# Perceiver-style latent update: cross-attention, recurrence, quantised feed-forwards, memory attention and state space

A Trainium2 kernel in raw Bass, and a series of changes to it. Each change is traced through the code, then its result is given.

The kernel takes 512 latents of width 512 through six stages, s0 to s5, and adds each stage's output to the resident tile X. Every engine runs its own stream of stage functions: SP loads, PE multiplies into the eight PSUM banks, ACT and DVE evacuate and transform, and Pool splits context chunks, scales weights and reduces over partitions. Most buffers are views at fixed byte offsets of one arena, so the same bytes serve several stages. Nothing is scheduled automatically: counting semaphores and wait_ge thresholds order the accesses of different engines, some semaphores are primed by Pool so that early passes do not stall, and mark semaphores such as pool_marks count named events. The weight pieces of s2 arrive in four FRAW slots and are transposed into FW, from which the up, gate and down matmuls read.

## The inputs

The reference program's inputs, by name, type and shape:

~~~text
x: float32 [1, 512, 512]
ctx_1024: float32 [1, 8192, 512]
mask_S2_ik0: int32 [8192]
L0_xattn_qkv_w: float32 [1536, 512]
L0_xattn_proj_w: float32 [512, 512]
L0_xattn_proj_b: float32 [512]
L0_attn_sin: float32 [2048, 32]
L0_attn_cos: float32 [2048, 32]
L0_attn_decay: float32 [16, 2, 1]
L0_attn_Wq: float32 [512, 512]
L0_attn_Wv: float32 [512, 512]
L0_attn_Wo: float32 [512, 512]
L0_attn_Wg: float32 [512, 512]
L0_attn_ln_g: float32 [512]
L0_attn_ln_b: float32 [512]
L0_ffn_w_gate: float32 [1536, 512]
L0_ffn_w_up: float32 [1536, 512]
L0_ffn_w_down: float32 [512, 1536]
L1_xattn_Wq: float32 [512, 512]
L1_xattn_Wkv: float32 [64, 512]
L1_xattn_Wc: float32 [512, 512]
L1_attn_W_in: float32 [2320, 512]
L1_attn_conv_w: float32 [1280, 4]
L1_attn_conv_b: float32 [1280]
L1_attn_dt_bias: float32 [16]
L1_attn_A_log: float32 [16]
L1_attn_D: float32 [16]
L1_attn_norm_w: float32 [1024]
L1_attn_W_out: float32 [512, 1024]
L1_ffn_w1: float32 [2048, 512]
L1_ffn_conv_w: float32 [2048, 1, 3]
L1_ffn_conv_b: float32 [2048]
L1_ffn_w2: float32 [512, 2048]
~~~

## The kernel

This version passes the check below. Parts that the changes do not touch are left out, as marked.

~~~python
from contextlib import ExitStack
import concourse.bass as bass
from concourse import mybir
F32 = mybir.dt.float32
F16 = mybir.dt.float16
BF16 = mybir.dt.bfloat16
I32 = mybir.dt.int32
U32 = mybir.dt.uint32
ALU = mybir.AluOpType
ACT = mybir.ActivationFunctionType
AX = mybir.AxisListType
RMAX = bass.bass_isa.ReduceOp.max
RADD = bass.bass_isa.ReduceOp.add
P = 128
D = 512
DT = D // P
N = 512
NT = N // P
M = 8192
MT = M // P
CH = 4
NCH = MT // CH
PAIRS = NCH // 2
EPS = 1e-5
ROUND = 12582912.0
FF0 = 1536
F0T = FF0 // P
QB = 32
ATT_H = 16
DH = D // ATT_H
SSM_H = 16
SSM_P = 64
SSM_I = SSM_H * SSM_P
SSM_N = 128
CONV = SSM_I + 2 * SSM_N
CVT = CONV // P
IT = SSM_I // P
PROJ = 2 * SSM_I + 2 * SSM_N + SSM_H
FF1 = 2048
F1T = FF1 // P
NEG = -1e30
Q_SCALE = float(D // 8) ** -0.5
def layout(v, np):
    def arr(name):
        return np.asarray(v[name])
    def blocks32(w):
        o, i = w.shape
        return w.reshape(o // QB, QB, i // P, P // QB, QB).transpose(3, 1, 2, 0, 4).reshape(P, (i // P) * o)
    def columns(x):
        return x.reshape(-1, P).T
# ... lines 51 to 54 left out
    out = {
# ... lines 56 to 68 left out
        "Wk1T": np.tile(wkv[:DH].T, (1, P // DH)), "Wv1T": wkv[DH:].T,
# ... lines 70 to 80 left out
def perceiver_kernel(nc, a, out):
    ctx = ExitStack()
    with ctx:
        def sb(name, shape, dt):
            return ctx.enter_context(nc.sbuf_tensor(name, shape, dt))
        def sem(name):
            return ctx.enter_context(nc.semaphore(name))
        X = sb("X", [P, NT, D], F32)
        XN = sb("XN", [P, NT, D], F32)
        XT = sb("XT", [P, DT, N], F32)
        IDENT = sb("IDENT", [P, P], F32)
        ONES = sb("ONES", [P, P], F32)
        MEANW = sb("MEANW", [P, P], F32)
        UPPER = sb("UPPER", [P, P], F32)
        IDENTB = sb("IDENTB", [P, P], BF16)
        FUTUREB = sb("FUTUREB", [P, P], BF16)
        ZROW = sb("ZROW", [1, D], F16)
        MASKI = sb("MASKI", [P, MT], I32)
        MASK = sb("MASK", [P, MT], F32)
        W_RECIP = sb("W_RECIP", [P, 8], F32)
        W_MEAN = sb("W_MEAN", [P, 2], F32)
        MASKC = sb("MASKC", [P, 2, CH], F32)
        EPSC = sb("EPSC", [P, 1], F32)
        STATS = sb("STATS", [P, NT, 6], F32)
        MV = sb("MV", [P, NT, 2], F32)
        STD = sb("STD", [P, NT], F32)
        RSTD = sb("RSTD", [P, NT], F32)
        COLS = sb("COLS", [P, 64], F32)
        SM = sb("SM", [P, 64], F32)
        arena = sb("arena", [P, 178 * 256], F32)
        PS = ctx.enter_context(nc.psum_tensor("PS", [P, 8, 512], F32))
        def view(at, shape, dt=F32):
            size = 2 if dt in (F16, BF16) else 4
            n = 1
            for s in shape:
                n *= s
            v = arena[:, at // 4:(at + n * size) // 4]
            if dt != F32:
                v = v.bitcast(dt)
            if len(shape) == 1:
                return v
            if len(shape) == 2:
                return v.rearrange("p (a b) -> p a b", a=shape[0])
            return v.rearrange("p (a b c) -> p a b c", a=shape[0], b=shape[1])
        K = 1024
        def marks(*names):
            return {name: n + 1 for n, name in enumerate(names)}
        PE_MARK = marks("s0_close", "s0_den", "s1_mean", "s1_var", "s4_dt_psum", "s5_row_psum", "s5_col_psum")
        DVE_MARK = marks("s0_mask", "s1_rstd", "w_scale", "s3_memidx", "s4_dtb", "s4_dta", "s5_xinv", "s5_row", "s5_amb2")
        ACT_MARK = marks("s1_std", "s4_softplus", "s4_rms")
        POOL_MARK = marks("s0_primed", "const_ready", "s1_wall", "s3_primed", "s3_iota", "s4_pad", "s5_pad", "s5_amb")
# ... lines 132 to 154 left out
        def settle(eng):
            eng.sem_inc(settled, 1)
# ... lines 157 to 175 left out
        def layernorm_act(act, stage):
            act.wait_ge(ln_var, NT * (stage + 1))
            act.activation(STD[:, :], MV[:, :, 1], ACT.Sqrt, bias=EPSC[:, 0:1]).then_inc(ln_std, 1)
        def transpose_x_pe(pe, stage):
            pe.wait_ge(ln_xn, NT * (stage + 1))
            for c in range(DT):
                for t in range(NT):
                    ins = pe.transpose(PS[:, c, t * P:(t + 1) * P], XN[:, t, c * P:(c + 1) * P], IDENT[:, :])
                ins.then_inc(xt_psum, 1)
        def transpose_x_act(act, stage):
            for c in range(DT):
                act.wait_ge(xt_psum, DT * stage + c + 1)
                act.copy(XT[:, c, :], PS[:, c, :]).then_inc(xt_ready, 1)
        class Order:
            def __init__(self, eng, s):
                self.eng, self.s, self.n = eng, s, 0
            def add(self, n):
                self.n += n
            def __call__(self, ins):
                self.n += 1
                ins.then_inc(self.s, 1)
                self.eng.wait_ge(self.s, self.n)
            def note(self, ins):
                self.n += 1
                ins.then_inc(self.s, 1)
            def wait(self):
                self.eng.wait_ge(self.s, self.n)
        ST = view(0, [MT, N])
        CR = view(128 * K, [2, CH, 512])
        CHI = view(144 * K, [2, CH, 512], F16)
        CLO = view(152 * K, [2, CH, 512], F16)
        QHI = view(160 * K, [DT, N], F16)
        QLO = view(164 * K, [DT, N], F16)
        PHI = view(160 * K, [CH, N], F16)
        PLO = view(172 * K, [CH, N], F16)
        PSUMS = view(164 * K, [N])
        RUNMAX = view(168 * K, [N])
        COLMAX = view(170 * K, [N])
        WQ = view(0, [DT, D])
        WK = view(8 * K, [DT, D])
        WQK = view(16 * K, [DT, D])
        WVT = XN
        PROJT = XT
        O = view(0, [NT, D])
        Z = view(8 * K, [DT, D])
        BIAS = view(16 * K, [D])
# ... lines 222 to 248 left out
        BANKS = 8
        AHEAD_SPLIT = 2
        AHEAD_TILES = CH + 1
        AHEAD_BANK = BANKS
        def s0_sp(sp):
            sp.dma_start(WQ, a["wq0"].rearrange("(t p) c -> p t c", p=P)).then_inc(w_in[0], 16)
            sp.dma_start(WK, a["wk0"].rearrange("(t p) c -> p t c", p=P)).then_inc(w_in[0], 16)
# ... lines 256 to 290 left out
            pool.sem_inc(s0_lo, AHEAD_SPLIT)
            for s in (s0_scores, s0_c_hi, s0_c_lo, s0_pv):
                pool.sem_inc(s, AHEAD_TILES)
            pool.sem_inc(s0_copied, AHEAD_BANK)
            pool.sem_inc(pool_marks, 1)
            pool.sem_inc(pool_marks, 1)
        def s0_pool(pool, link):
            with pool.Fori(0, PAIRS) as i:
                for b in range(2):
                    c = i * 2 + b
                    pool.wait_ge(s0_chunk[b], i * 16 + 16)
                    pool.wait_ge(s0_scores, c * CH + 1)
                    settle(pool)
                    pool.tensor_scalar(CHI[:, b], CR[:, b], 1.0, 0.0, ALU.mult, ALU.add).then_inc(s0_hi, 1)
                    pool.wait_ge(s0_hi, c + 1 + AHEAD_SPLIT)
                    pool.tensor_tensor(CLO[:, b], CR[:, b], CHI[:, b], ALU.subtract).then_inc(s0_lo, 1)
            pool.wait_ge(s0_max, MT + 1)
            link(pool.partition_all_reduce(COLMAX, RUNMAX, P, RMAX))
            pool.wait_ge(s0_copied, MT + AHEAD_BANK)
            pool.wait_ge(dve_marks, DVE_MARK["s0_mask"])
            with pool.Fori(0, PAIRS) as i:
                for b in range(2):
                    c = i * 2 + b
                    for j in range(CH):
                        pool.tensor_tensor(ST[:, c * CH + j, :], ST[:, c * CH + j, :], COLMAX,
                                           ALU.subtract).then_inc(s0_shift, 1)
                        if j == 0:
                            pool.wait_ge(s0_row[b], i * 16 + 16)
                            pool.wait_ge(s0_maskc, c + 1)
                            pool.wait_ge(s0_pv, c * CH + 1)
                            settle(pool)
                        pool.tensor_scalar(CHI[:, b, j, :], CR[:, b, j, :], MASKC[:, b, j:j + 1], 0.0,
                                           ALU.mult, ALU.add).then_inc(s0_c_hi, 1)
        def s0_act(act, link):
            layernorm_act(act, 0)
            for c in range(DT):
                act.wait_ge(s0_wqk_psum, c + 1)
                act.copy(WQK[:, c, :], PS[:, 4 + c, :]).then_inc(s0_wqk, 1)
            transpose_x_act(act, 0)
            for c in range(DT):
                act.wait_ge(s0_q_psum, c + 1)
                act.activation(QHI[:, c, :], PS[:, c, :], ACT.Copy, scale=Q_SCALE).then_inc(s0_q_hi, 1)
            with act.Fori(0, PAIRS) as i:
                for b in range(2):
                    for j in range(CH):
                        k = (i * 2 + b) * CH + j
                        act.wait_ge(s0_scores, k + 1 + AHEAD_TILES)
                        act.activation(ST[:, k, :], PS[:, b * CH + j, :], ACT.Copy).then_inc(s0_copied, 1)
            with act.Fori(0, PAIRS) as i:
                for b in range(2):
                    c = i * 2 + b
                    for j in range(CH):
                        k = c * CH + j
                        act.wait_ge(s0_shift, k + 1)
                        act.activation(ST[:, k, :], ST[:, k, :], ACT.Exp).then_inc(s0_exp, 1)
                        act.wait_ge(s0_exp, k + 1)
                        act.wait_ge(s0_pv, k + 2)
                        settle(act)
                        act.copy(PHI[:, j, :], ST[:, k, :]).then_inc(s0_p_hi, 1)
            for c in range(DT):
                act.wait_ge(s0_z_psum, c + 1)
                act.copy(Z[:, c, :], PS[:, 4 + c, :]).then_inc(s0_z, 1)
                if c:
                    add_round(act, c - 1)
        def s0_dve(dve, link):
            layernorm_dve(dve, 0, link)
            dve.wait_ge(mask_in, 16)
            dve.tensor_scalar(MASK[:, :], MASKI[:, :], 0.0, None, ALU.not_equal).then_inc(dve_marks, 1)
            for c in range(DT):
                dve.wait_ge(s0_q_hi, c + 1)
# ... lines 361 to 393 left out
            for t in range(NT):
                dve.tensor_scalar(O[:, t, :], PS[:, t, :], COLS[:, t:t + 1], None, ALU.mult).then_inc(s0_o, 1)
            for p in range(4):
                requantise(dve, link, p)
# ... lines 398 to 400 left out
            for t in range(NT):
                dve.wait_ge(out_psum, t + 1)
                dve.tensor_tensor(X[:, t, :], PS[:, t, :], X[:, t, :], ALU.add).then_inc(x_done, 1)
        def s0_pe(pe):
            pe.wait_ge(w_in[0], 32)
            for c in range(DT):
# ... lines 407 to 473 left out
        RW = view(18 * K, [4, DT, D])
        STATE = view(50 * K, [DT, N])
        SQ = STATE
        Y = view(58 * K, [DT, N])
        GATE = view(66 * K, [DT, N])
        RSTDB = view(74 * K, [N])
        WABS = view(0, [2, 2048])
        LAM, LNG, LNB = SM[:, 0:DT], SM[:, DT:2 * DT], SM[:, 2 * DT:3 * DT]
# ... lines 482 to 489 left out
        def s1_loads(sp):
            for n, name in enumerate(("WvT", "WqT", "WgT", "WoT")):
                sp.dma_start(RW[:, n], a[name].rearrange("(t p) c -> p t c", p=P)).then_inc(w_in[1], 16)
            for dst, name in ((LAM, "lam"), (LNG, "lng"), (LNB, "lnb")):
                sp.dma_start(dst, a[name]).then_inc(w_in[1], 16)
        def s1_pool(pool, link):
            scale_pieces(pool, 0, 10)
            pool.wait_ge(s1_abs, 8)
            pool.partition_all_reduce(COLS[:, 56:64], COLS[:, 48:56], P, RADD).then_inc(pool_marks, 1)
        def s1_act(act, link):
            act.wait_ge(x_done, NT * 1)
            for r in range(2):
# ... lines 502 to 521 left out
            act.activation(RSTDB, PS[:, 5, :], ACT.Sqrt, bias=EPSC[:, 0:1]).then_inc(act_marks, 1)
        def s1_dve(dve, link):
            layernorm_dve(dve, 1, link)
            requantise(dve, link, 4)
# ... lines 526 to 554 left out
            for t in range(NT):
                dve.wait_ge(out_psum, NT * 1 + t + 1)
                dve.tensor_tensor(X[:, t, :], PS[:, t, :], X[:, t, :], ALU.add).then_inc(x_done, 1)
        def s1_pe(pe):
            transpose_x_pe(pe, 1)
            pe.wait_ge(xt_ready, DT * 2)
# ... lines 561 to 584 left out
                ins.then_inc(out_psum, 1)
        UP = view(0, [F0T, N])
        GT = view(24 * K, [F0T, N])
        SG = view(48 * K, [F0T, N])
        PIECE = FF0
        PIECES = 3 * F0T * D // PIECE
        FRAW = view(76 * K, [4, PIECE])
        NBLK = PIECE // QB
        BSC = view(100 * K, [PIECES, NBLK])
        BRC = view(102 * K + 512, [PIECES, NBLK])
        FW = view(106 * K, [3, F0T * D])
        FWP = view(106 * K, [PIECES, PIECE])
        UPW = FW[:, 0].rearrange("p (t o) -> p t o", t=DT)
        GTW = FW[:, 1].rearrange("p (t o) -> p t o", t=DT)
        DNW = FW[:, 2].rearrange("p (t o) -> p t o", t=F0T)
        TILE_MAG = view(105 * K, [2, F0T])
        SLICES = 3
        PER = F0T // SLICES
        AM = COLS[:, 8:13]
        AR = COLS[:, 16:21]
        SC = COLS[:, 24:29]
        RC = COLS[:, 32:37]
        s2_raw = [sem(f"s2_raw{i}") for i in range(4)]
        s2_brc = sem("s2_brc")
        s2_scaled = sem("s2_scaled")
        s2_rounded = sem("s2_rounded")
# ... lines 611 to 627 left out
        def s2_loads(sp):
            for p in range(PIECES):
                if p >= 4:
                    sp.wait_ge(s2_w, p - 3)
                sp.dma_start(FRAW[:, p % 4, :], a["ffnB"][p]).then_inc(s2_raw[p % 4], 16)
        def requantise(dve, link, p):
# ... lines 634 to 639 left out
            if p >= 2:
# ... lines 641 to 646 left out
                dve.transpose(FWP[:, p, :], FRAW[:, p % 4, :]).then_inc(s2_w, 1)
        def scale_pieces(pool, start, end):
            for p in range(start, end):
                w = FRAW[:, p % 4, :].rearrange("p (k s) -> p k s", s=QB)
                pool.wait_ge(s2_brc, p + 1)
                pool.tensor_tensor(w, w, BRC[:, p, :].unsqueeze(2).to_broadcast([P, NBLK, QB]),
                                   ALU.mult).then_inc(s2_scaled, 1)
        def add_round(act, p):
            act.wait_ge(s2_scaled, p + 1)
            act.activation(FRAW[:, p % 4, :], FRAW[:, p % 4, :], ACT.Copy, bias=ROUND).then_inc(s2_rounded, 1)
        def tiles(v, k):
            return v[:, k * PER:(k + 1) * PER, :]
        def s2_pool(pool, link):
            for n in range(3):
                if n == 1:
                    scale_pieces(pool, 10, PIECES)
                pool.wait_ge(s2_mag, n + 1)
                pool.partition_all_reduce(AR[:, n:n + 1], AM[:, n:n + 1], P, RMAX).then_inc(s2_all, 1)
            pool.wait_ge(s2_scale, 3)
            for k in range(SLICES):
                link(pool.tensor_scalar(tiles(UP, k), tiles(UP, k), RC[:, 2:3], ROUND, ALU.mult, ALU.add))
                pool.tensor_scalar(tiles(UP, k), tiles(UP, k), -ROUND, SC[:, 2:3], ALU.add, ALU.mult).then_inc(s2_up_q, 1)
            for n in range(3, 5):
                pool.wait_ge(s2_mag, n + 1)
                pool.partition_all_reduce(AR[:, n:n + 1], AM[:, n:n + 1], P, RMAX).then_inc(s2_all, 1)
        def s2_act(act, link):
            layernorm_act(act, 2)
            transpose_x_act(act, 2)
            for g in range(F0T):
                act.wait_ge(s2_up_psum, g + 1)
                act.copy(UP[:, g, :], PS[:, (2 * g) % 8, :]).then_inc(s2_up, 1)
                if g % 2 == 0 and g < 8:
                    add_round(act, 8 + g // 2)
            act.wait_ge(s2_scale, 2)
            for k in range(SLICES):
                act.activation(tiles(GT, k), tiles(GT, k), ACT.Copy, scale=RC[:, 1:2], bias=ROUND).then_inc(s2_gt_r, 1)
            for k in range(SLICES):
                act.wait_ge(s2_gt_q, k + 1)
                act.activation(tiles(SG, k), tiles(GT, k), ACT.Sigmoid).then_inc(s2_sg, 1)
            for k in range(SLICES):
                act.wait_ge(s2_sg, k + 1)
                act.activation(tiles(SG, k), tiles(SG, k), ACT.Copy, scale=65536.0, bias=ROUND).then_inc(s2_sg_r, 1)
            act.wait_ge(s2_scale, 4)
            for k in range(SLICES):
                act.activation(tiles(GT, k), tiles(GT, k), ACT.Copy, scale=RC[:, 3:4], bias=ROUND).then_inc(s2_p_r, 1)
            act.wait_ge(s2_scale, 5)
            for k in range(SLICES):
                act.activation(tiles(GT, k), tiles(GT, k), ACT.Copy, scale=RC[:, 4:5], bias=ROUND).then_inc(s2_h_r, 1)
        def s2_dve(dve, link):
            def scale_of(n, last=None):
                dve.wait_ge(s2_all, n + 1)
                if last is not None:
                    link(dve.tensor_scalar(AR[:, n:n + 1], AR[:, n:n + 1], SC[:, last:last + 1], None, ALU.mult))
                link(dve.tensor_scalar(SC[:, n:n + 1], AR[:, n:n + 1], 1.0 / 32767.0, 1e-12, ALU.mult, ALU.max))
                if last is None:
                    dve.reciprocal(RC[:, n:n + 1], SC[:, n:n + 1]).then_inc(s2_scale, 1)
                else:
                    link(dve.reciprocal(RC[:, n:n + 1], SC[:, n:n + 1]))
                    dve.tensor_scalar(RC[:, n:n + 1], RC[:, n:n + 1], SC[:, last:last + 1], None,
                                      ALU.mult).then_inc(s2_scale, 1)
                dve.wait_ge(s2_scale, n + 1)
            def magnitude(n, v):
                dve.tensor_reduce(AM[:, n:n + 1], v, AX.XY, ALU.max, apply_absolute_value=True).then_inc(s2_mag, 1)
            layernorm_dve(dve, 2, link, finish=False)
            link.wait()
# ... lines 712 to 714 left out
            for t in range(NT):
                dve.tensor_scalar(XN[:, t, :], XN[:, t, :], ROUND, SC[:, 0:1], ALU.subtract, ALU.mult).then_inc(ln_xn, 1)
            def tile_magnitudes(g):
                dve.wait_ge(s2_gt, g + 1)
                dve.tensor_reduce(TILE_MAG[:, 0, g:g + 1], GT[:, g, :], AX.X, ALU.max,
                                  apply_absolute_value=True).then_inc(s2_tmag, 1)
                dve.wait_ge(s2_up, g + 1)
                dve.tensor_reduce(TILE_MAG[:, 1, g:g + 1], UP[:, g, :], AX.X, ALU.max,
                                  apply_absolute_value=True).then_inc(s2_tmag, 1)
            for g in range(F0T):
                dve.wait_ge(s2_gt_psum, g + 1)
                dve.tensor_copy(GT[:, g, :], PS[:, (2 * g + 1) % 8, :]).then_inc(s2_gt, 1)
                if g:
                    tile_magnitudes(g - 1)
                if g % 2 and g < 8:
                    requantise(dve, link, 10 + g // 2)
            tile_magnitudes(F0T - 1)
            dve.wait_ge(s2_tmag, 2 * F0T)
            for n in range(2):
                dve.tensor_reduce(AM[:, n + 1:n + 2], TILE_MAG[:, n, :], AX.X, ALU.max).then_inc(s2_mag, 1)
            scale_of(1)
            scale_of(2)
# ... lines 737 to 740 left out
            for k in range(SLICES):
# ... lines 742 to 745 left out
                dve.tensor_reduce(TILE_MAG[:, 0, k:k + 1], tiles(GT, k), AX.XY, ALU.max,
                                  apply_absolute_value=True).then_inc(s2_tmag, 1)
            dve.wait_ge(s2_tmag, 2 * F0T + SLICES)
            dve.tensor_reduce(AM[:, 3:4], TILE_MAG[:, 0, 0:SLICES], AX.X, ALU.max).then_inc(s2_mag, 1)
            scale_of(3)
            for k in range(SLICES):
                dve.wait_ge(s2_p_r, k + 1)
                dve.wait_ge(s2_up_q, k + 1)
                link(dve.scalar_tensor_tensor(out=tiles(GT, k), in0=tiles(GT, k), scalar=ROUND, in1=tiles(UP, k),
                                              op0=ALU.subtract, op1=ALU.mult))
                dve.tensor_reduce(TILE_MAG[:, 1, k:k + 1], tiles(GT, k), AX.XY, ALU.max,
                                  apply_absolute_value=True).then_inc(s2_tmag, 1)
            dve.wait_ge(s2_tmag, 2 * F0T + 2 * SLICES)
            dve.tensor_reduce(AM[:, 4:5], TILE_MAG[:, 1, 0:SLICES], AX.X, ALU.max).then_inc(s2_mag, 1)
            scale_of(4, last=3)
            for k in range(SLICES):
# ... lines 762 to 764 left out
            for t in range(NT):
                dve.wait_ge(out_psum, NT * 2 + t + 1)
                dve.tensor_tensor(X[:, t, :], PS[:, t, :], X[:, t, :], ALU.add).then_inc(x_done, 1)
        def s2_pe(pe):
            transpose_x_pe(pe, 2)
            pe.wait_ge(xt_ready, DT * 3)
            pe.wait_ge(s2_w, 8)
            for g in range(F0T):
                if g >= 4:
                    pe.wait_ge(s2_up, g - 3)
                    pe.wait_ge(s2_gt, g - 3)
                for w, bank, done in ((UPW, (2 * g) % 8, s2_up_psum), (GTW, (2 * g + 1) % 8, s2_gt_psum)):
                    for c in range(DT):
# ... lines 778 to 798 left out
        QS = view(146 * K, [DT, N])
        TRAW = view(154 * K, [2048])
        TMID = view(162 * K, [2048])
        TOP8 = view(170 * K, [2, NT, 8])
        IDX8 = view(171 * K, [2, NT, 8], U32)
        TOPV = view(172 * K, [NCH, NT])
        TOPI = view(172 * K + 512, [NCH, NT])
        FROM_END = view(173 * K, [NCH, NT], I32)
        FROM_ENDF = view(173 * K + 512, [NCH, NT])
        BEST = view(174 * K, [NT])
        MEMIDX = view(174 * K + 64, [NT], U32)
        NMAX = view(174 * K + 512, [NT * ATT_H])
        RS3 = view(175 * K, [NT * ATT_H])
        MEM = view(106 * K, [NT, D])
        MEMT = view(114 * K, [DT, N])
        MKT = view(122 * K, [N])
        MVAL = view(124 * K, [NT, DH])
        PB = view(126 * K, [6, N])
        ATTT = view(138 * K, [DT, N])
        PTB = view(154 * K, [2, NT, N])
        UNITS = NT * ATT_H
        LAG = 4
# ... lines 821 to 843 left out
        s3_pt = [sem("s3_pt_even"), sem("s3_pt_odd")]
        s3_pv = sem("s3_pv")
        s3_rs = sem("s3_rs")
        s3_pn = sem("s3_pn")
        s3_attt = sem("s3_attt")
        def s3_sp(sp):
            sp.wait_ge(s2_w, PIECES)
            sp.dma_start(WQ1, a["Wq1T"].rearrange("(t p) c -> p t c", p=P)).then_inc(w_in[3], 16)
            sp.dma_start(WK1, a["Wk1T"].rearrange("(t p) c -> p t c", p=P)).then_inc(w_in[3], 16)
            sp.dma_start(WV1, a["Wv1T"].rearrange("(t p) c -> p t c", p=P)).then_inc(w_in[3], 16)
            sp.dma_start(WC1, a["Wc1T"].rearrange("(t p) c -> p t c", p=P)).then_inc(w_in[3], 16)
            sp.wait_ge(pool_marks, POOL_MARK["s3_primed"])
            sp.wait_ge(s2_gt_psum, F0T)
            with sp.Fori(0, PAIRS) as i:
                for b in range(2):
                    sp.wait_ge(s3_hi, i * 2 + b + 1)
                    sp.wait_ge(s3_lo, i * 2 + b + 1)
                    sp.dma_start(CR3[:, b], a["ctxT"][i * 2 + b]).then_inc(s3_chunk[b], 16)
                sp.wait_ge(x_done, NT * 3)
                sp.wait_ge(s3_clip, i + 1)
                sp.dma_start(TRAW, a["w12"][i]).then_inc(s3_piece, 16)
            s4_loads(sp)
        def s3_pool(pool, link):
            pool.sem_inc(s3_hi, AHEAD_SPLIT)
            pool.sem_inc(s3_lo, AHEAD_SPLIT)
            pool.sem_inc(s3_clip, 1)
            pool.sem_inc(s3_scores, AHEAD_TILES)
            pool.sem_inc(s3_idx, AHEAD_BANK)
            pool.sem_inc(pool_marks, 1)
            pool.wait_ge(s2_gt_psum, F0T)
            with pool.Fori(0, PAIRS) as i:
                for b in range(2):
                    c = i * 2 + b
                    pool.wait_ge(s3_chunk[b], i * 16 + 16)
                    pool.wait_ge(s3_scores, c * CH + 1)
                    settle(pool)
                    pool.tensor_scalar(CHI3[:, b], CR3[:, b], 1.0, 0.0, ALU.mult, ALU.add).then_inc(s3_hi, 1)
                    pool.wait_ge(s3_hi, c + 1 + AHEAD_SPLIT)
                    pool.tensor_tensor(CLO3[:, b], CR3[:, b], CHI3[:, b], ALU.subtract).then_inc(s3_lo, 1)
            pool.wait_ge(x_done, NT * 3)
            pool.iota(FROM_END, pattern=[[-CH * P, NCH], [0, NT]], base=M, channel_multiplier=0).then_inc(pool_marks, 1)
            pool.wait_ge(dve_marks, DVE_MARK["s3_memidx"])
            for t in range(NT):
                pool.indirect_dma_start(out=MEM[:, t, :], out_offset=None, in_=a["ctx"],
                                        in_offset=bass.IndirectOffsetOnAxis(ap=MEMIDX[:, t:t + 1], axis=0)
                                        ).then_inc(s3_mem, 16)
            for u in range(UNITS):
                pool.wait_ge(s3_rs, u + 1)
                pool.tensor_scalar(PB[:, u % 6, :], PB[:, u % 6, :], RS3[:, u:u + 1], 1.0,
                                   ALU.mult, ALU.mult).then_inc(s3_pn, 1)
        def s3_act(act, link):
            layernorm_act(act, 3)
            transpose_x_act(act, 3)
            for e in range(DT):
                act.wait_ge(s3_q_psum, e + 1)
                act.copy(QHI3[:, e, :], PS[:, 4 + e, :]).then_inc(s3_q_hi, 1)
                act.wait_ge(s3_q_lo, e + 1)
                act.activation(QS[:, e, :], PS[:, 4 + e, :], ACT.Copy, scale=float(DH) ** -0.5).then_inc(s3_qs, 1)
            for c in range(DT):
                act.wait_ge(s3_memt_psum, c + 1)
                act.copy(MEMT[:, c, :], PS[:, c, :]).then_inc(s3_memt, 1)
            def turn(u):
                h, t = u // NT, u % NT
                act.wait_ge(s3_pt_psum, u + 1)
                if h >= 2:
                    act.wait_ge(s3_pv, h - 1)
                act.copy(PTB[:, h % 2, :, t * P:(t + 1) * P],
                         PS[:, 4 + u % 2, :].rearrange("p (m l) -> p m l", m=NT)).then_inc(s3_pt[1], 1)
            for u in range(UNITS + LAG):
# ... lines 913 to 920 left out
                if u >= LAG + 3 and (u - LAG - 3) % 16 == 15:
                    g = (u - LAG - 3) // 16
                    act.wait_ge(s3_pv, 4 * (g + 1))
                    act.copy(ATTT[:, g, :], PS[:, 6 + g % 2, :]).then_inc(s3_attt, 1)
            act.wait_ge(s3_pv, ATT_H)
            act.copy(ATTT[:, DT - 1, :], PS[:, 6 + (DT - 1) % 2, :]).then_inc(s3_attt, 1)
        def s3_dve(dve, link):
            layernorm_dve(dve, 3, link)
            for e in range(DT):
                dve.wait_ge(s3_q_hi, e + 1)
                dve.tensor_tensor(QLO3[:, e, :], PS[:, 4 + e, :], QHI3[:, e, :], ALU.subtract).then_inc(s3_q_lo, 1)
            with dve.Fori(0, PAIRS) as i:
# ... lines 933 to 947 left out
                dve.wait_ge(s3_clip, i + 2)
                dve.tensor_scalar(TMID, TMID, -1.0, ROUND, ALU.max, ALU.add).then_inc(s3_whole, 1)
                dve.wait_ge(s3_whole, i + 1)
                dve.tensor_scalar(W12B[:, i, :], TMID, ROUND, None, ALU.subtract).then_inc(s3_tern, 1)
            dve.wait_ge(pool_marks, POOL_MARK["s3_iota"])
            link(dve.tensor_copy(FROM_ENDF, FROM_END))
# ... lines 954 to 962 left out
            def turn(u):
                h, t = u // NT, u % NT
                dve.wait_ge(s3_pt_psum, u + 1)
                if h >= 2:
                    dve.wait_ge(s3_pv, h - 1)
                dve.tensor_copy(PTB[:, h % 2, :, t * P:(t + 1) * P],
                                PS[:, 4 + u % 2, :].rearrange("p (m l) -> p m l", m=NT)).then_inc(s3_pt[0], 1)
# ... lines 970 to 979 left out
            for t in range(NT):
                dve.wait_ge(out_psum, NT * 3 + t + 1)
                dve.tensor_tensor(X[:, t, :], PS[:, 4 + t, :], X[:, t, :], ALU.add).then_inc(x_done, 1)
        def s3_pe(pe):
            transpose_x_pe(pe, 3)
            pe.wait_ge(xt_ready, DT * 4)
# ... lines 986 to 1024 left out
            def logits(u):
                h, t = u // NT, u % NT
                rows = slice(DH * (h % 4), DH * (h % 4) + DH)
                if u >= 4:
                    pe.wait_ge(s3_p, u - 3)
                pe.matmul(PS[:, u % 4, :], QS[rows, h // 4, t * P:(t + 1) * P], MKT[rows, :],
                          start=True, stop=True).then_inc(s3_logits, 1)
            def turn(u):
                pe.wait_ge(s3_pn, u + 1)
                if u >= 2:
                    pe.wait_ge(s3_pt[u % 2], u // 2)
                for m in range(NT):
                    ins = pe.transpose(PS[:, 4 + u % 2, m * P:(m + 1) * P], PB[:, u % 6, m * P:(m + 1) * P],
                                       IDENT[:, :])
                ins.then_inc(s3_pt_psum, 1)
            def weigh(h):
                pe.wait_ge(s3_pt[0], 2 * h + 2)
                pe.wait_ge(s3_pt[1], 2 * h + 2)
                if h >= 8:
                    pe.wait_ge(s3_attt, h // 4 - 1)
                for m in range(NT):
                    ins = pe.matmul(PS[DH * (h % 4):DH * (h % 4) + DH, 6 + (h // 4) % 2, :], MVAL[:, m, :],
                                    PTB[:, h % 2, m, :], start=(m == 0), stop=(m == NT - 1))
                ins.then_inc(s3_pv, 1)
# ... lines 1049 to 1061 left out
        WIN = view(0, [DT, PROJ])
        WOUT = view(37 * K, [IT, D])
        XBC = view(85 * K, [CVT, N + 3])
        CV = view(106 * K, [CVT, N])
        ZG = view(127 * K, [NT, SSM_I])
        YS = view(143 * K, [NT, SSM_I])
        DTX = view(85 * K, [SSM_I])
        WDTX = view(89 * K, [SSM_I])
        DECAY = view(93 * K, [SSM_H, P])
        BNAT = view(163 * K, [P])
        HS = view(101 * K, [SSM_I])
        TMP = view(159 * K, [SSM_I])
        YT = view(106 * K, [IT, N])
        SMALL = 164 * K
        CONVW = view(SMALL, [CVT, 4])
        CONVB = view(SMALL + 256, [CVT])
        DTB = view(SMALL + 512, [SSM_H])
        ALOG = view(SMALL + 768, [SSM_H])
        SSMD = view(SMALL + 1024, [SSM_H])
        NORMW = view(SMALL + 1280, [IT])
        DTV = view(SMALL + 1536, [NT, SSM_H])
        DTA = view(SMALL + 1792, [NT, SSM_H])
        DTE = view(SMALL + 2048, [NT, SSM_H])
        LA = view(SMALL + 2304, [3, SSM_H])
        ELA = view(SMALL + 2560, [3, SSM_H])
        NLA = view(SMALL + 2816, [SSM_H])
        MS = view(SMALL + 3072, [NT])
        RMS = view(SMALL + 3328, [NT])
# ... lines 1090 to 1113 left out
        def heads(v, n=SSM_H):
            return v.rearrange("p (h c) -> p h c", h=n)
        def s4_loads(sp):
            sp.dma_start(WIN, a["WinT"].rearrange("(t p) c -> p t c", p=P)).then_inc(w_in[4], 16)
            sp.dma_start(WOUT, a["WoutT"].rearrange("(t p) c -> p t c", p=P)).then_inc(w_in[4], 16)
        def s4_sp(sp):
            sp.wait_ge(x_done, NT * 4)
            for dst, name in ((CONVW, "convw"), (CONVB, "convb"), (NORMW, "normw")):
                sp.dma_start(dst, a[name]).then_inc(small_in, 16)
            for dst, name in ((DTB, "dtb"), (ALOG, "alog"), (SSMD, "ssmd")):
                sp.dma_start(dst, a[name].partition_broadcast(P)).then_inc(small_in, 16)
        def s4_pool(pool, link):
            pool.wait_ge(x_done, NT * 4)
            pool.memset(XBC[:, :, 0:3], 0.0).then_inc(pool_marks, 1)
# ... lines 1128 to 1311 left out
        XQT = view(85 * K, [DT, N], BF16)
        HT = view(89 * K, [F1T, N + 2])
        CO = view(122 * K, [F1T, N])
        HQ = view(154 * K, [F1T, N], BF16)
        ROWSC = view(170 * K, [N])
        AMX = view(172 * K, [N])
        AMB = view(174 * K, [N])
        HSC = view(176 * K, [N])
        FCW = view(0, [F1T, 3])
        FCB = view(1 * K, [F1T])
        HABS = view(2 * K, [2, N])
        XCL = COLS[:, 0:4]
        XSC = COLS[:, 4:8]
        XINV = COLS[:, 8:12]
        OSC = COLS[:, 20:24]
# ... lines 1327 to 1332 left out
        s5_hq = sem("s5_hq")
        def s5_sp(sp):
            sp.wait_ge(x_done, NT * 5)
            sp.dma_start(FCW, a["fconvw"]).then_inc(w_in[5], 16)
            sp.dma_start(FCB, a["fconvb"]).then_inc(w_in[5], 16)
        def s5_pool(pool, link):
            pool.wait_ge(x_done, NT * 5)
            pool.memset(HT[:, :, 0:1], 0.0)
            pool.memset(HT[:, :, N + 1:N + 2], 0.0).then_inc(pool_marks, 1)
            pool.wait_ge(s5_mag, F1T + 1)
            pool.partition_all_reduce(AMB, AMX, P, RMAX).then_inc(pool_marks, 1)
        def s5_act(act, link):
            layernorm_act(act, 5)
            for c in range(DT):
                act.wait_ge(xt_psum, DT * 5 + c + 1)
                act.copy(XQT[:, c, :], PS[:, c, :]).then_inc(xt_ready, 1)
            for g in range(F1T):
                act.wait_ge(s5_conv, g + 1)
                act.activation(CO[:, g, :], CO[:, g, :], ACT.Silu).then_inc(s5_silu, 1)
                act.wait_ge(s5_silu, g + 1)
                if g >= 2:
                    act.wait_ge(s5_mag, g)
                act.activation(HABS[:, g % 2, :], CO[:, g, :], ACT.Abs).then_inc(s5_habs, 1)
        def s5_dve(dve, link):
            layernorm_dve(dve, 5, link, finish=False)
            link.wait()
# ... lines 1359 to 1362 left out
            for t in range(NT):
                link(dve.tensor_scalar(XN[:, t, :], XN[:, t, :], XSC[:, t:t + 1], ROUND, ALU.mult, ALU.add))
                dve.tensor_scalar(XN[:, t, :], XN[:, t, :], ROUND, None, ALU.subtract).then_inc(ln_xn, 1)
            dve.tensor_scalar(XINV, XCL, 1.0 / 127.0, W_MEAN[:, 0:1], ALU.mult, ALU.mult).then_inc(dve_marks, 1)
            dve.wait_ge(w_in[5], 32)
# ... lines 1368 to 1372 left out
            def magnitude(g):
                dve.wait_ge(s5_habs, g + 1)
                dve.wait_ge(s5_mag, g + 1)
                dve.tensor_tensor(AMX, HABS[:, g % 2, :], AMX, ALU.max).then_inc(s5_mag, 1)
# ... lines 1377 to 1388 left out
            dve.wait_ge(pool_marks, POOL_MARK["s5_amb"])
            dve.tensor_scalar(AMB, AMB, 1e-5, None, ALU.max).then_inc(dve_marks, 1)
            dve.wait_ge(dve_marks, DVE_MARK["s5_amb2"])
            link(dve.reciprocal(HSC, AMB))
            link(dve.tensor_scalar(HSC, HSC, 127.0, None, ALU.mult))
            for g in range(F1T):
                link(dve.tensor_tensor(CO[:, g, :], CO[:, g, :], HSC, ALU.mult))
                dve.tensor_scalar(HQ[:, g, :], CO[:, g, :], ROUND, ROUND, ALU.add, ALU.subtract).then_inc(s5_hq, 1)
            dve.wait_ge(pe_marks, PE_MARK["s5_col_psum"])
            link(dve.tensor_scalar(OSC, PS[:, 4, 0:NT], 1.0 / 127.0, W_MEAN[:, 1:2], ALU.mult, ALU.mult))
            for t in range(NT):
                dve.wait_ge(out_psum, NT * 5 + t + 1)
                dve.scalar_tensor_tensor(out=X[:, t, :], in0=PS[:, t, :], scalar=OSC[:, t:t + 1], in1=X[:, t, :],
                                         op0=ALU.mult, op1=ALU.add).then_inc(x_done, 1)
        def s5_pe(pe):
            transpose_x_pe(pe, 5)
            pe.wait_ge(dve_marks, DVE_MARK["s5_xinv"])
# ... lines 1406 to 1417 left out
                                    start=(c == 0), stop=(c == DT - 1))
                ins.then_inc(s5_h_psum, 1)
            pe.wait_ge(dve_marks, DVE_MARK["s5_amb2"])
            for t in range(NT):
                ins = pe.matmul(PS[:, 4, t:t + 1], AMB[0:1, t * P:(t + 1) * P], ONES[0:1, 0:1], start=True, stop=True)
            ins.then_inc(pe_marks, 1)
            pe.wait_ge(s5_hq, F1T)
            for t in range(NT):
                for g in range(F1T):
                    ins = pe.matmul(PS[:, t, :], HQ[:, g, t * P:(t + 1) * P], W2B[:, g, :],
                                    start=(g == 0), stop=(g == F1T - 1))
                ins.then_inc(out_psum, 1)
        out_done = sem("out_done")
        block = ctx.enter_context(nc.Block())
        @block.sync
        def _(sp):
            sp.dma_start(X[:, :, :], a["x"].rearrange("(t p) c -> p t c", p=P)).then_inc(x_in, 16)
            for part in (s0_sp, s3_sp, s4_sp, s5_sp):
                part(sp)
            sp.wait_ge(x_done, NT * 6)
            sp.dma_start(out.rearrange("(t p) c -> p t c", p=P), X[:, :, :]).then_inc(out_done, 16)
            sp.wait_ge(out_done, 16)
        @block.gpsimd
        def _(pool):
            link = Order(pool, pool_order)
            setup_pool(pool, link)
            for part in (s0_pool, s1_pool, s2_pool, s3_pool, s4_pool, s5_pool):
                part(pool, link)
        @block.scalar
        def _(act):
            link = Order(act, act_order)
            act.wait_ge(pool_marks, POOL_MARK["const_ready"])
            for part in (s0_act, s1_act, s2_act, s3_act, s4_act, s5_act):
                part(act, link)
        @block.vector
        def _(dve):
            link = Order(dve, dve_order)
            dve.wait_ge(x_in, 16)
            dve.wait_ge(pool_marks, POOL_MARK["const_ready"])
            for part in (s0_dve, s1_dve, s2_dve, s3_dve, s4_dve, s5_dve):
                part(dve, link)
        @block.tensor
        def _(pe):
            pe.wait_ge(pool_marks, POOL_MARK["const_ready"])
            for part in (s0_pe, s1_pe, s2_pe, s3_pe, s4_pe, s5_pe):
                part(pe)
def kernel(**inputs):
# ... lines 1465 to 1470 left out
    for name, value in layout(inputs, np).items():
        value = np.ascontiguousarray(value)
        arrays[f"in_{name}"] = value
        aps[name] = nc.dram_tensor(f"in_{name}", value.shape, mb.dt.from_np(value.dtype), kind="ExternalInput").ap()
    out = nc.dram_tensor("out_latents", (N, D), F32, kind="ExternalOutput").ap()
# ... lines 1476 to 1479 left out
~~~

## The check

Each version is built for the chip and then run in the instruction-level simulator with its race detector on. The run must end, and the outputs must be finite and agree with the reference within bounds. A version can fail by a data race (a PSUM bank conflict among them), a semaphore race, a deadlock, NaN or inf, wrong values, a read of memory that it has not written, or a refusal by the build. The simulator fills memory that was never written with NaN and refuses most reads of bytes that still belong to an earlier tile.

## Change 1, to the kernel above

~~~diff
--- before.py
+++ after.py
@@ -594,8 +594,8 @@
         BRC = view(102 * K + 512, [PIECES, NBLK])
         FW = view(106 * K, [3, F0T * D])
         FWP = view(106 * K, [PIECES, PIECE])
-        UPW = FW[:, 0].rearrange("p (t o) -> p t o", t=DT)
-        GTW = FW[:, 1].rearrange("p (t o) -> p t o", t=DT)
+        GTW = FW[:, 0].rearrange("p (t o) -> p t o", t=DT)
+        UPW = FW[:, 1].rearrange("p (t o) -> p t o", t=DT)
         DNW = FW[:, 2].rearrange("p (t o) -> p t o", t=F0T)
         TILE_MAG = view(105 * K, [2, F0T])
         SLICES = 3
~~~

The change swaps two views of the feed-forward weight buffer, so that GTW names FW[:, 0] and UPW names FW[:, 1]. Two things are to be checked: whether the pieces that a["ffnB"] delivers into FW[:, 0] and FW[:, 1] are the gate and the up weights respectively, and whether the wait on s2_w for 8 in s2_pe covers every piece that either view reads.

`PIECES` is 3 * 12 * 512 / 1536 = 12, and `FW` and `FWP` both start at `106 * K`. A third of FW is 6144 floats, which is four pieces: FW[:, 0] is pieces 0 to 3 and FW[:, 1] is pieces 4 to 7. The diff changes neither `layout` nor `s2_loads` nor the writes of FWP. The kernel above agrees with the reference while UPW names pieces 0 to 3, so those are the up weights and pieces 4 to 7 the gate weights. After the swap the matmuls for `s2_up_psum` use gate weights, and those for `s2_gt_psum` use up weights.

The roles are not interchangeable. `act.activation(tiles(SG, k), tiles(GT, k), ACT.Sigmoid)` takes the sigmoid of GT alone, so it now acts on the up projection.

Each `dve.transpose(FWP[:, p, :], ...)` adds one to `s2_w`, and `pe.wait_ge(s2_w, 8)` covers pieces 0 to 7, both views under either name. Nothing is read early. The run ends with finite output computed from the wrong gate, so the values are wrong.

Verdict: it gives wrong values.

Result: the version gave wrong values.

~~~text
output 0 (1, 512, 512): relative error 7.593e-02 (under 2e-2 is asked for); farthest at (0, 1, 478): -0.11475290358066559 for -1.5419933795928955
~~~

## Change 2, to the kernel above

~~~diff
--- before.py
+++ after.py
@@ -594,8 +594,8 @@
         BRC = view(102 * K + 512, [PIECES, NBLK])
         FW = view(106 * K, [3, F0T * D])
         FWP = view(106 * K, [PIECES, PIECE])
-        UPW = FW[:, 0].rearrange("p (t o) -> p t o", t=DT)
-        GTW = FW[:, 1].rearrange("p (t o) -> p t o", t=DT)
+        GTW = FW[:, 0].rearrange("p (t o) -> p t o", t=DT)
+        UPW = FW[:, 1].rearrange("p (t o) -> p t o", t=DT)
         DNW = FW[:, 2].rearrange("p (t o) -> p t o", t=F0T)
         TILE_MAG = view(105 * K, [2, F0T])
         SLICES = 3
@@ -657,7 +657,7 @@
         def tiles(v, k):
             return v[:, k * PER:(k + 1) * PER, :]
         def s2_pool(pool, link):
-            for n in range(3):
+            for n in range(4):
                 if n == 1:
                     scale_pieces(pool, 10, PIECES)
                 pool.wait_ge(s2_mag, n + 1)
~~~

The change swaps the thirds of FW that UPW and GTW name, and lengthens the first reduction loop of s2_pool from three passes to four. Two things are to be checked: whether the order of the pieces in a["ffnB"] matches the new views, and whether each count of s2_all that scale_of waits for means that the AR column it reads has been written.

FW[:, 0] holds pieces 0 to 3 of `a["ffnB"]` and FW[:, 1] pieces 4 to 7. The diff leaves `layout` and `s2_loads` alone, and the kernel above is right with UPW on the first four. The swap therefore puts the sigmoid on the up projection. That fault shows only when outputs are compared, after the run.

The first loop of `s2_pool` now reduces columns 0 to 3, and `for n in range(3, 5)` still follows, so AR[:, 3:4] is written twice. The first write lifts `s2_all` to 4, which releases `scale_of(3)` on DVE, whose `dve.tensor_scalar(SC[:, n:n + 1], AR[:, n:n + 1], ...)` reads that column. Before the second write Pool waits for `s2_scale` at 3, given by `scale_of(2)`, and for `s2_mag` at 4, given by the reduction into AM[:, 3:4]. Both stand before the read in DVE's stream, so no wait puts the second write after it. This is a data race.

The repeat would also lift `s2_all` to 5 and release `scale_of(4)` before AR[:, 4:5] is reduced. That comes later, since the repeat itself causes it.

Verdict: it fails with a data race.

Result: the version failed with a data race.

~~~text
RaceCondition: Single-core race (core 0)
WRITE(COLS) without proper synchronization with prior op READ(COLS) which is DVE instruction #483, but this WRITE is only synchronized with DVE instructions through #482.
Prior Instruction I-2389 : DVE TensorScalarPtr wait:S[s2_all]>=4 out=[dt.float32@COLS_set+27:[[64, 128], [1, 1]]] in=[dt.float32@COLS_set+19:[[64, 128], [1, 1]], 0.00003051850947599719, 0.000000000001] op0=AluOpType.mult reverse0=False op1=AluOpType.max reverse1=False apply_transpose=False is_tensor_scalar_addr=False is_scalar_tensor_tensor=False is_tensor_tensor_scan=False negate_second_output=False  update:S[dve_order]++1
[cut]
~~~

## Change 3, to the kernel above

~~~diff
--- before.py
+++ after.py
@@ -853,7 +853,7 @@
             sp.dma_start(WV1, a["Wv1T"].rearrange("(t p) c -> p t c", p=P)).then_inc(w_in[3], 16)
             sp.dma_start(WC1, a["Wc1T"].rearrange("(t p) c -> p t c", p=P)).then_inc(w_in[3], 16)
             sp.wait_ge(pool_marks, POOL_MARK["s3_primed"])
-            sp.wait_ge(s2_gt_psum, F0T)
+            sp.wait_ge(s2_up_psum, F0T)
             with sp.Fori(0, PAIRS) as i:
                 for b in range(2):
                     sp.wait_ge(s3_hi, i * 2 + b + 1)
@@ -870,7 +870,7 @@
             pool.sem_inc(s3_scores, AHEAD_TILES)
             pool.sem_inc(s3_idx, AHEAD_BANK)
             pool.sem_inc(pool_marks, 1)
-            pool.wait_ge(s2_gt_psum, F0T)
+            pool.wait_ge(s2_up_psum, F0T)
             with pool.Fori(0, PAIRS) as i:
                 for b in range(2):
                     c = i * 2 + b
@@ -1427,6 +1427,11 @@
                     ins = pe.matmul(PS[:, t, :], HQ[:, g, t * P:(t + 1) * P], W2B[:, g, :],
                                     start=(g == 0), stop=(g == F1T - 1))
                 ins.then_inc(out_psum, 1)
+        SP_PARTS = [s0_sp, (lambda *a: None), (lambda *a: None), s3_sp, s4_sp, s5_sp]
+        POOL_PARTS = [s0_pool, s1_pool, s2_pool, s3_pool, s4_pool, s5_pool]
+        ACT_PARTS = [s0_act, s1_act, s2_act, s3_act, s4_act, s5_act]
+        DVE_PARTS = [s0_dve, s1_dve, s2_dve, s3_dve, s4_dve, s5_dve]
+        PE_PARTS = [s0_pe, s1_pe, s2_pe, s3_pe, s4_pe, s5_pe]
         out_done = sem("out_done")
         block = ctx.enter_context(nc.Block())
         @block.sync
~~~

The change makes s3_sp and s3_pool wait on s2_up_psum instead of s2_gt_psum, and defines five lists of stage functions. Two things are to be checked: whether every matmul that reads bytes under CR3, CHI3 or CLO3 has finished once s2_up_psum reaches F0T, and whether the new lists leave the parts that each engine runs, and their order, as they were.

For each g, `s2_pe` lists `(UPW, (2 * g) % 8, s2_up_psum)` before the GTW entry, and the Trainium skill's page on TensorE says matmuls complete in program order. With `s2_up_psum` at 12, the four GTW matmuls of g = 11 may still be open. Pool, however, runs `s2_pool` before `s3_pool`, and there stands `pool.wait_ge(s2_scale, 3)`. The third count comes from `scale_of(2)`, which DVE reaches after its loop over g, whose last pass has `dve.wait_ge(s2_gt_psum, g + 1)` for 12. The GTW matmuls are thus done before Pool writes CHI3 or CLO3.

SP also waits for `POOL_MARK["s3_primed"]`, which is 4. Pool gives that fourth mark inside `s3_pool`, beyond the same wait, so the load into CR3 is behind the GTW matmuls too. The new threshold is reached: `s2_act` already waits for `s2_up_psum` at 12.

The five lists only bind names. The engine bodies iterate over their own literal tuples, such as `(s0_sp, s3_sp, s4_sp, s5_sp)`, which the diff leaves alone, so each stream keeps its parts and their order.

Verdict: it passes the check.

Result: the version passed the check.

## Change 4, to the kernel above

This one passes the check and is taken as given; a later change starts from it.

~~~diff
--- before.py
+++ after.py
@@ -300,7 +300,6 @@
                     c = i * 2 + b
                     pool.wait_ge(s0_chunk[b], i * 16 + 16)
                     pool.wait_ge(s0_scores, c * CH + 1)
-                    settle(pool)
                     pool.tensor_scalar(CHI[:, b], CR[:, b], 1.0, 0.0, ALU.mult, ALU.add).then_inc(s0_hi, 1)
                     pool.wait_ge(s0_hi, c + 1 + AHEAD_SPLIT)
                     pool.tensor_tensor(CLO[:, b], CR[:, b], CHI[:, b], ALU.subtract).then_inc(s0_lo, 1)
@@ -318,7 +317,6 @@
                             pool.wait_ge(s0_row[b], i * 16 + 16)
                             pool.wait_ge(s0_maskc, c + 1)
                             pool.wait_ge(s0_pv, c * CH + 1)
-                            settle(pool)
                         pool.tensor_scalar(CHI[:, b, j, :], CR[:, b, j, :], MASKC[:, b, j:j + 1], 0.0,
                                            ALU.mult, ALU.add).then_inc(s0_c_hi, 1)
         def s0_act(act, link):
@@ -876,7 +874,6 @@
                     c = i * 2 + b
                     pool.wait_ge(s3_chunk[b], i * 16 + 16)
                     pool.wait_ge(s3_scores, c * CH + 1)
-                    settle(pool)
                     pool.tensor_scalar(CHI3[:, b], CR3[:, b], 1.0, 0.0, ALU.mult, ALU.add).then_inc(s3_hi, 1)
                     pool.wait_ge(s3_hi, c + 1 + AHEAD_SPLIT)
                     pool.tensor_tensor(CLO3[:, b], CR3[:, b], CHI3[:, b], ALU.subtract).then_inc(s3_lo, 1)
~~~

## Change 5, on top of change 4

~~~diff
--- before.py
+++ after.py
@@ -851,7 +851,7 @@
             sp.dma_start(WV1, a["Wv1T"].rearrange("(t p) c -> p t c", p=P)).then_inc(w_in[3], 16)
             sp.dma_start(WC1, a["Wc1T"].rearrange("(t p) c -> p t c", p=P)).then_inc(w_in[3], 16)
             sp.wait_ge(pool_marks, POOL_MARK["s3_primed"])
-            sp.wait_ge(s2_gt_psum, F0T)
+            sp.wait_ge(s2_up_psum, F0T)
             with sp.Fori(0, PAIRS) as i:
                 for b in range(2):
                     sp.wait_ge(s3_hi, i * 2 + b + 1)
@@ -868,12 +868,13 @@
             pool.sem_inc(s3_scores, AHEAD_TILES)
             pool.sem_inc(s3_idx, AHEAD_BANK)
             pool.sem_inc(pool_marks, 1)
-            pool.wait_ge(s2_gt_psum, F0T)
+            pool.wait_ge(s2_up_psum, F0T)
             with pool.Fori(0, PAIRS) as i:
                 for b in range(2):
                     c = i * 2 + b
                     pool.wait_ge(s3_chunk[b], i * 16 + 16)
                     pool.wait_ge(s3_scores, c * CH + 1)
+                    settle(pool)
                     pool.tensor_scalar(CHI3[:, b], CR3[:, b], 1.0, 0.0, ALU.mult, ALU.add).then_inc(s3_hi, 1)
                     pool.wait_ge(s3_hi, c + 1 + AHEAD_SPLIT)
                     pool.tensor_tensor(CLO3[:, b], CR3[:, b], CHI3[:, b], ALU.subtract).then_inc(s3_lo, 1)
~~~

The change makes s3_sp and s3_pool wait on s2_up_psum rather than s2_gt_psum, and puts settle(pool) back into the loop of s3_pool. Two things are to be checked: whether the restored increment of settled leaves the waits before the write of CHI3 in force, and whether the last GTW matmuls read no bytes that CR3, CHI3 or CLO3 may already overwrite.

`settle(pool)` is `eng.sem_inc(settled, 1)`, one instruction put between the waits and the tensor_scalar. The waits keep their thresholds. `s3_chunk[b]` must reach i * 16 + 16, so load i of slot b has landed in full. `s3_scores` must reach c * 4 + 1; `AHEAD_TILES` primes it with 5, so 4 * (c - 1) score tiles are done, which is every tile up to chunk c - 2, the previous user of slot b. The increment lowers neither count, and adding to a semaphore cannot block a wait_ge.

`s2_up_psum` at 12 may leave the four GTW matmuls of g = 11 outstanding, since UPW comes first in each g. Before `s3_pool`, Pool's stream holds `pool.wait_ge(s2_scale, 3)`. `scale_of(2)` gives that count, and DVE reaches it only past its own `dve.wait_ge(s2_gt_psum, g + 1)` with g = 11. All GTW reads are over before Pool writes CHI3 or CLO3.

SP's load of CR3 waits for `pool_marks` at 4, the mark Pool sets in `s3_pool` after that same wait. No byte is overwritten under a GTW matmul.

Verdict: it passes the check.

Result: the version passed the check.

## Change 6, to the kernel above

This one passes the check and is taken as given; a later change starts from it.

~~~diff
--- before.py
+++ after.py
@@ -318,7 +318,6 @@
                             pool.wait_ge(s0_row[b], i * 16 + 16)
                             pool.wait_ge(s0_maskc, c + 1)
                             pool.wait_ge(s0_pv, c * CH + 1)
-                            settle(pool)
                         pool.tensor_scalar(CHI[:, b, j, :], CR[:, b, j, :], MASKC[:, b, j:j + 1], 0.0,
                                            ALU.mult, ALU.add).then_inc(s0_c_hi, 1)
         def s0_act(act, link):
~~~

## Change 7, on top of change 6

This one passes the check and is taken as given; later changes start from it.

~~~diff
--- before.py
+++ after.py
@@ -300,7 +300,6 @@
                     c = i * 2 + b
                     pool.wait_ge(s0_chunk[b], i * 16 + 16)
                     pool.wait_ge(s0_scores, c * CH + 1)
-                    settle(pool)
                     pool.tensor_scalar(CHI[:, b], CR[:, b], 1.0, 0.0, ALU.mult, ALU.add).then_inc(s0_hi, 1)
                     pool.wait_ge(s0_hi, c + 1 + AHEAD_SPLIT)
                     pool.tensor_tensor(CLO[:, b], CR[:, b], CHI[:, b], ALU.subtract).then_inc(s0_lo, 1)
~~~

## Change 8, on top of change 7

~~~diff
--- before.py
+++ after.py
@@ -655,24 +655,27 @@
         def tiles(v, k):
             return v[:, k * PER:(k + 1) * PER, :]
         def s2_pool(pool, link):
-            for n in range(3):
+            for n in range(4):
                 if n == 1:
                     scale_pieces(pool, 10, PIECES)
                 pool.wait_ge(s2_mag, n + 1)
                 pool.partition_all_reduce(AR[:, n:n + 1], AM[:, n:n + 1], P, RMAX).then_inc(s2_all, 1)
-            pool.wait_ge(s2_scale, 3)
+            pool.wait_ge(s2_scale, 4)
             for k in range(SLICES):
-                link(pool.tensor_scalar(tiles(UP, k), tiles(UP, k), RC[:, 2:3], ROUND, ALU.mult, ALU.add))
-                pool.tensor_scalar(tiles(UP, k), tiles(UP, k), -ROUND, SC[:, 2:3], ALU.add, ALU.mult).then_inc(s2_up_q, 1)
-            for n in range(3, 5):
-                pool.wait_ge(s2_mag, n + 1)
-                pool.partition_all_reduce(AR[:, n:n + 1], AM[:, n:n + 1], P, RMAX).then_inc(s2_all, 1)
+                link(pool.tensor_scalar(tiles(UP, k), tiles(UP, k), RC[:, 3:4], ROUND, ALU.mult, ALU.add))
+                pool.tensor_scalar(tiles(UP, k), tiles(UP, k), -ROUND, SC[:, 3:4], ALU.add, ALU.mult).then_inc(s2_up_q, 1)
+            pool.wait_ge(s2_mag, 5)
+            pool.partition_all_reduce(AR[:, 4:5], AM[:, 4:5], P, RMAX).then_inc(s2_all, 1)
+        def take_up(act, start, end):
+            for g in range(start, end):
+                act.wait_ge(s2_up_psum, g + 1)
+                act.copy(UP[:, g, :], PS[:, (F0T + g) % 8, :]).then_inc(s2_up, 1)
         def s2_act(act, link):
             layernorm_act(act, 2)
             transpose_x_act(act, 2)
             for g in range(F0T):
-                act.wait_ge(s2_up_psum, g + 1)
-                act.copy(UP[:, g, :], PS[:, (2 * g) % 8, :]).then_inc(s2_up, 1)
+                act.wait_ge(s2_gt_psum, g + 1)
+                act.copy(GT[:, g, :], PS[:, g % 8, :]).then_inc(s2_gt, 1)
                 if g % 2 == 0 and g < 8:
                     add_round(act, 8 + g // 2)
             act.wait_ge(s2_scale, 2)
~~~

The change reorders the reductions of s2_pool, scales UP by column 3, defines take_up, and has s2_act copy GT, not UP, from PSUM. Two things are to be checked: whether the bank s2_act reads for GT is the one s2_pe fills and no other engine's copy conflicts, and whether s2_up reaches the counts that s2_pe and tile_magnitudes wait for.

`s2_pe` still lists `(GTW, (2 * g + 1) % 8, s2_gt_psum)`, so the gate tile of g = 0 is in bank 1. The new ACT line copies `PS[:, g % 8, :]`, which is bank 0, the bank that the UPW matmuls of g = 0 fill. `s2_dve` is unchanged and also waits for `s2_gt_psum` at g + 1, then runs `dve.tensor_copy(GT[:, g, :], PS[:, (2 * g + 1) % 8, :])`. The first increment of `s2_gt_psum` therefore releases two engines that both write GT[:, 0, :]. Each waits on PE and neither on the other, so the two writes are a data race, with up values against gate values.

The diff moves the `s2_up` increments of `s2_act` into `take_up` and calls it nowhere. DVE would then stop in `tile_magnitudes(0)` at g = 1, and PE at g = 4, both wanting `s2_up` at 1. Those stops come second: DVE's copy of tile 0 precedes its stop, and ACT's needs only the first `s2_gt_psum` count. Pool's use of RC[:, 3:4] on UP, whose scale `scale_of(2)` puts in column 2, lies later still.

Verdict: it fails with a data race.

Result: the version failed with a data race.

~~~text
RaceCondition: Single-core race (core 0)
WRITE(arena) without proper synchronization with prior op WRITE(arena) which is DVE instruction #414, but this WRITE is only synchronized with DVE instructions through #413.
Prior Instruction I-2244 : DVE TensorCopy wait:S[s2_gt_psum]>=1 out=[dt.float32@arena_set+6144:[[45568, 128], [1, 512]]] in=[dt.float32@PS_set+512:[[4096, 128], [1, 512]]]  update:S[s2_gt]++1
Current Instruction I-991 : ACT TensorCopy wait:S[s2_gt_psum]>=1 out=[dt.float32@arena_set+6144:[[45568, 128], [1, 512]]] in=[dt.float32@PS_set:[[4096, 128], [1, 512]]]  update:S[s2_gt]++1
  F
~~~
